# First full version of a post-norm layer: banded softmax mixing, layer norm, and a routed top-2 mixture of experts, written with explicit semaphores on five engines

A Trainium2 kernel in raw Bass, reviewed for correctness before it was run.

## The reference

~~~python
import numpy as np
import jax
import jax.numpy as jnp
def _softmax(x, axis=-1):
    return jax.nn.softmax(x, axis=axis)
def _gelu(x):
    return jax.nn.gelu(x, approximate=True)
def _silu(x):
    return jax.nn.silu(x)
def _sigmoid(x):
    return jax.nn.sigmoid(x)
def _layernorm(x, axis=-1, eps=1e-05):
    m = jnp.mean(x, axis=axis, keepdims=True)
    v = jnp.var(x, axis=axis, keepdims=True)
    return (x - m) / jnp.sqrt(v + eps)
def _scatter_add(tgt, idx, src, axis=0):
    return tgt.at[idx].add(src)
def _segment_sum(src, seg, n):
    return jax.ops.segment_sum(src, seg, n)
kernel_name = 'mk_seq_postln_d1_jaxref_r4_90f13b'
def setup_inputs(seed: int=0):
    np.random.seed(seed)
    _w = jnp.asarray
    def _L0_attn_setup():
        import jax, jax.numpy as jnp
        import numpy as np
        B, L, D = (8, 1024, 256)
        K = 32
        key = jax.random.key(seed)
        kx, kw, kb = jax.random.split(key, 3)
        x = jax.random.normal(kx, (B, L, D), dtype=jnp.float32)
        W = jax.random.normal(kw, (K, D), dtype=jnp.float32) * 0.02
        b = jax.random.normal(kb, (K,), dtype=jnp.float32) * 0.02
        return {'x': x, 'W': W, 'b': b}
    _L0_attn_in = _L0_attn_setup()
    def _L0_ffn_setup():
        import jax, jax.numpy as jnp
        import numpy as np
        E, K = (8, 2)
        DM, DE = (256, 704)
        B, S = (1, 512)
        EPS = 1e-06
        def _rmsnorm(x, w):
            var = jnp.mean(jnp.square(x), axis=-1, keepdims=True)
            return x * jax.lax.rsqrt(var + EPS) * w
        key = jax.random.key(seed)
        kx, kg, k1, k2, k3 = jax.random.split(key, 5)
        def kaiming_uniform(k, shape, fan_in):
            bound = 1.0 / np.sqrt(fan_in)
            return jax.random.uniform(k, shape, jnp.float32, -bound, bound)
        return {'x': jax.random.normal(kx, (B, S, DM), jnp.float32), 'gate_w': kaiming_uniform(kg, (E, DM), DM), 'rms_w': jnp.ones((DM,), jnp.float32), 'W1': kaiming_uniform(k1, (E, DE, DM), DE * DM), 'W2': kaiming_uniform(k2, (E, DE, DM), DE * DM), 'W3': kaiming_uniform(k3, (E, DM, DE), DM * DE)}
    _L0_ffn_in = _L0_ffn_setup()
    _d = {'L0_attn_x': _L0_attn_in['x'], 'L0_attn_W': _L0_attn_in['W'], 'L0_attn_b': _L0_attn_in['b'], 'L0_ffn_gate_w': _L0_ffn_in['gate_w'], 'L0_ffn_rms_w': _L0_ffn_in['rms_w'], 'L0_ffn_W1': _L0_ffn_in['W1'], 'L0_ffn_W2': _L0_ffn_in['W2'], 'L0_ffn_W3': _L0_ffn_in['W3']}
    _x0 = _d['L0_attn_x']
    _d['L0_attn_x'] = jax.random.normal(jax.random.fold_in(jax.random.key(seed), 1), (4, 1024, 256), dtype=_x0.dtype)
    del _x0
    return _d
def reference(L0_attn_x, L0_attn_W, L0_attn_b, L0_ffn_gate_w, L0_ffn_rms_w, L0_ffn_W1, L0_ffn_W2, L0_ffn_W3):
    def _L0_attn_ref(x, W, b):
        import jax, jax.numpy as jnp
        import numpy as np
        B, L, D = (8, 1024, 256)
        K = 32
        logits = jnp.einsum('bld,kd->blk', x, W) + b
        w = jax.nn.softmax(logits, axis=-1)
        Bn, Ln, Dn = x.shape
        Kn = w.shape[-1]
        xp = jnp.pad(x, ((0, 0), (0, Kn - 1), (0, 0)))
        out = jnp.zeros_like(x)
        for d in range(Kn):
            out = out + w[:, :, d:d + 1] * xp[:, d:d + Ln]
        return out
    def _L0_ffn_ref(x, gate_w, rms_w, W1, W2, W3):
        import jax, jax.numpy as jnp
        import numpy as np
        E, K = (8, 2)
        DM, DE = (256, 704)
        B, S = (1, 512)
        EPS = 1e-06
        def _rmsnorm(x, w):
            var = jnp.mean(jnp.square(x), axis=-1, keepdims=True)
            return x * jax.lax.rsqrt(var + EPS) * w
        y = _rmsnorm(x, rms_w)
        logits = jnp.einsum('bsd,ed->bse', y, gate_w)
        vals, idx = jax.lax.top_k(logits, K)
        w = jax.nn.softmax(vals, axis=-1)
        w_full = jnp.einsum('bsk,bske->bse', w, jax.nn.one_hot(idx, E, dtype=x.dtype))
        up = jnp.einsum('bsd,end->bsen', y, W1)
        gate = jnp.einsum('bsd,end->bsen', y, W2)
        h = jax.nn.silu(up) * gate
        out = jnp.einsum('bsen,emn->bsem', h, W3)
        comb = jnp.einsum('bsem,bse->bsm', out, w_full)
        return x + comb
    x = L0_attn_x
    x = _layernorm(x + _L0_attn_ref(x, L0_attn_W, L0_attn_b), axis=-1)
    x = _layernorm(x + _L0_ffn_ref(x, L0_ffn_gate_w, L0_ffn_rms_w, L0_ffn_W1, L0_ffn_W2, L0_ffn_W3), axis=-1)
    return x
_drawn_inputs = setup_inputs
def setup_inputs(seed=0):
    import zlib
    import numpy as np
    out = dict(_drawn_inputs(seed))
    spreads = {'L0_ffn_rms_w': (1.0, 0.6)}
    factors = {'L0_attn_b': 8.0,
     'L0_ffn_gate_w': 64.0,
     'L0_ffn_W1': 64.0,
     'L0_ffn_W2': 64.0,
     'L0_ffn_W3': 64.0}
    for name, (base, spread) in spreads.items():
        noise = np.random.default_rng([zlib.crc32(name.encode()), seed]).standard_normal(out[name].shape)
        drawn = base * np.exp(spread * noise) if base else spread * noise
        out[name] = jnp.asarray(drawn.astype(out[name].dtype))
    for name, factor in factors.items():
        out[name] = (out[name] * factor).astype(out[name].dtype)
    return out
~~~

## The kernel

A first version; none has passed the check yet.

The kernel computes the whole layer on one core in raw engine programs. It covers the 32-tap softmax band as a skewed-matrix matmul, the first layer norm, RMS norm and top-2 routing, the expert FFN, and the second layer norm. Token-expert pairs are sorted by expert into at most 71 segments of 128 slots, with one-hot matmuls building the slot lists. Each segment gathers its rows from `y_d`, runs one expert whose weights stay resident in SBUF, and scatters its rows into `moe_d`. Loops stay rolled per engine, with gathers, matmuls, evacuations and scatters of neighbouring segments overlapped.

~~~python
import concourse.bass as bass
from concourse import mybir
from contextlib import ExitStack
F32 = mybir.dt.float32
BF16 = mybir.dt.bfloat16
I32 = mybir.dt.int32
U32 = mybir.dt.uint32
ALU = mybir.AluOpType
ACT = mybir.ActivationFunctionType
AXX = mybir.AxisListType.X
P = 128
class Chain:
    def __init__(self, eng, sem):
        self.eng, self.sem, self.n, self.shift = eng, sem, 0, None
    def link(self, ins):
        ins.then_inc(self.sem, 1)
        self.n += 1
        self.eng.wait_ge(self.sem, self.n if self.shift is None else self.shift + self.n)
    def enter(self, i, per):
        self.start, self.per, self.shift = self.n, per, i * per
    def leave(self, rounds):
        assert self.n == self.start + self.per, (self.n - self.start, self.per)
        self.n, self.shift = self.start + self.per * rounds, None
def build(nc, x, x_t, band_w_t, band_b, gate_w_t, rms_w, w12, w3_main, w3_tail, out):
    B, L, D = x.shape
    KB = band_b.shape[1]
    E = gate_w_t.shape[1]
    TAIL = w3_tail.shape[1]
    N = B * L
    NT = N // P
    TB = L // P
    KC = D // P
    DE = w12.shape[2] // (2 * KC)
    TOPK = 2
    NC = TOPK * NT
    ST = NC + E - 1
    PAIRS = (ST - 3) // 2
    HALF = DE // 2
    FC = (DE + P - 1) // P
    FOFF = [f * P for f in range(FC - 1)] + [DE - P]
    BW = 160
    EW = 2 * KC * DE
    EW3 = FC * D
    LN_EPS, RMS_EPS = 1e-5, 1e-6
    RB = 8
    assert ST % 2 == 1 and E == 8 and B % 2 == 0 and TB % 4 == 0 and BW >= P + KB and TAIL == DE - (FC - 1) * P
    band_d = nc.dram_tensor("band_d", [NT, P * (BW + 1)], F32).ap()
    y_d = nc.dram_tensor("y_d", [N, D], F32).ap()
    moe_d = nc.dram_tensor("moe_d", [TOPK * N + P, D], F32).ap()
    x_rows = x.rearrange("b (j p) d -> b p j d", p=P)
    out_rows = out.rearrange("b (j p) d -> b p j d", p=P)
    moe_pairs = moe_d[0:TOPK * N, :].rearrange("(k t p) d -> t p k d", k=TOPK, p=P)
    with ExitStack() as ctx:
        def sb(name, shape, dt=F32):
            return ctx.enter_context(nc.sbuf_tensor(name, shape, dt))
        def sem(name):
            return ctx.enter_context(nc.semaphore(name))
        bank = [ctx.enter_context(nc.psum_tensor(f"bank{i}", [P, 512], F32)) for i in range(4)]
        up_ps = ctx.enter_context(nc.psum_tensor("up_ps", [P, 2, 512], F32))
        gate_ps = ctx.enter_context(nc.psum_tensor("gate_ps", [P, 2, 512], F32))
        w12_sb = sb("w12_sb", [P, E * EW])
        w3_sb = sb("w3_sb", [P, E * EW3])
        xt_sb = [w12_sb[:, (E - 2) * EW + p * KC * L:(E - 2) * EW + (p + 1) * KC * L]
                 .rearrange("p (c l) -> p c l", c=KC) for p in range(2)]
        assert 2 * KC * L <= 2 * EW
        tok = sb("tok", [P, B * (TB + 1), D])
        ident = sb("ident", [P, P])
        tri = sb("tri", [P, P], BF16)
        ones = sb("ones", [P, P], BF16)
        zero_b = sb("zero_b", [P, 2 * ST], BF16)
        zeros = sb("zeros", [P, BW + 1])
        iota_p = sb("iota_p", [P, P], BF16)
        iota_s = sb("iota_s", [P, ST], BF16)
        iota_e = sb("iota_e", [P, E])
        row_1 = sb("row_1", [P, 1])
        combo = sb("combo", [P, NC])
        band_wt = sb("band_wt", [P, KC, KB])
        gate_wt = sb("gate_wt", [P, KC, E])
        bias_sb = sb("bias_sb", [P, KB])
        rms_sb = sb("rms_sb", [P, D])
        stats = sb("stats", [P, NT, 6])
        mean = sb("mean", [P, NT])
        rstd = sb("rstd", [P, NT])
        var = sb("var", [P, NT])
        root = sb("root", [P, NT])
        tmp = sb("tmp", [P, NT])
        shift = sb("shift", [P, NT])
        ssq = sb("ssq", [P, NT])
        soft_s = sb("soft_s", [P, TB])
        rl_sb = sb("rl_sb", [P, TB, E])
        top_v = sb("top_v", [P, TB, 8])
        top_i = sb("top_i", [P, TB, 8], U32)
        val = sb("val", [P, NT, TOPK])
        idx_f = sb("idx_f", [P, NT, TOPK])
        mix_w = sb("mix_w", [P, TOPK, NT])
        seg = [sb(f"seg{q}", [P, E]) for q in range(2)]
        seg_n = sb("seg_n", [P, E])
        seg_i = sb("seg_i", [P, E], I32)
        pos_f = sb("pos_f", [P, NC])
        pos_i = sb("pos_i", [P, NC], I32)
        part_i = sb("part_i", [P, NC], I32)
        lo_f = sb("lo_f", [P, NC])
        hi_f = sb("hi_f", [P, NC])
        list_f = sb("list_f", [P, ST])
        list_z = sb("list_z", [P, ST])
        dst_i = sb("dst_i", [P, ST], I32)
        src_i = sb("src_i", [P, ST], I32)
        owner = sb("owner", [P, ST], I32)
        gat_i = [sb(f"gat_i{q}", [P, 1], I32) for q in range(2)]
        sca_i = [sb(f"sca_i{q}", [P, 1], I32) for q in range(2)]
        arena = sb("arena", [P, 3900])
        def carve(at, sizes):
            views = []
            for n, dt, pattern, dims in sizes:
                words = n if dt in (F32, I32) else n // 2
                v = arena[:, at:at + words]
                v = v if dt == F32 else v.bitcast(dt)
                views.append(v.rearrange(pattern, **dims) if pattern else v)
                at += words
            assert at <= 3900, at
            return views
        a = carve(0, [(D, F32, None, {})] * 4 + [(D, F32, "p (c n) -> p c n", dict(c=KC))] * 2
                  + [(TB * KB, F32, "p (j k) -> p j k", dict(k=KB))] * 2
                  + [(2 * P, F32, None, {})] * 6)
        y_sb, yt_sb, prob, band_sb, band_t = a[0:4], a[4:6], a[6:8], a[8:12], a[12:14]
        a = carve(6 * D, [(NC * E, F32, "p (k t e) -> p k t e", dict(k=TOPK, e=E))]
                  + [(NT * E, F32, "p (t e) -> p t e", dict(e=E))] * 2
                  + [(NT * E, BF16, "p (t e) -> p t e", dict(e=E))]
                  + [(P, BF16, None, {})] * RB + [(2 * ST, BF16, "p (a j) -> p a j", dict(a=2))] * RB)
        chosen, scan, picked, oh_lo, oh_hi = a[0], a[1:3], a[3], a[4:4 + RB], a[4 + RB:]
        own_cmp = carve(6 * D, [(ST * E, F32, "p (j e) -> p j e", dict(e=E))])[0]
        a = carve(0, [(D, F32, None, {})] * 2 + [(D, F32, "p (c n) -> p c n", dict(c=KC))] * 2
                  + [(D, F32, None, {})] * 2 + [(DE, F32, None, {})] * 2
                  + [(FC * P, F32, "p (f n) -> p f n", dict(n=P))])
        yg, ygt, o_sb, silu_sb, hid, hid_t = a[0:2], a[2:4], a[4:6], a[6], a[7], a[8]
        pair = carve(0, [(TOPK * D, F32, "p (k d) -> p k d", dict(k=TOPK))] * 4)
        square = carve(14 * D, [(D, F32, None, {})])[0]
        zero_ready = sem("zero_ready")
        const_ready = sem("const_ready")
        consts_in = sem("consts_in")
        band_zeroed = sem("band_zeroed")
        x_in = sem("x_in")
        xt_in = [sem(f"xt_in{q}") for q in range(2)]
        logits_ready = sem("logits_ready")
        logits_used = sem("logits_used")
        shifted = sem("shifted")
        exp_done = sem("exp_done")
        prob_ready = sem("prob_ready")
        skewed = [sem(f"skewed{q}") for q in range(2)]
        band_in = [sem(f"band_in{q}") for q in range(4)]
        bandt_ready = sem("bandt_ready")
        bandt_done = sem("bandt_done")
        mixed = sem("mixed")
        mix_used = sem("mix_used")
        dve_chain = sem("dve_chain")
        dve_tick = sem("dve_tick")
        var_ready = sem("var_ready")
        root_ready = sem("root_ready")
        z_ready = sem("z_ready")
        sq_done = sem("sq_done")
        y_ready = sem("y_ready")
        y_out = [sem(f"y_out{q}") for q in range(4)]
        yt_ready = sem("yt_ready")
        yt_done = sem("yt_done")
        routed = sem("routed")
        router_used = sem("router_used")
        gap_ready = sem("gap_ready")
        gap_exp = sem("gap_exp")
        picked_ready = sem("picked_ready")
        ranks_ready = sem("ranks_ready")
        onehot_ready = sem("onehot_ready")
        onehot_used = sem("onehot_used")
        list_ready = sem("list_ready")
        lists_done = sem("lists_done")
        w3_zeroed = sem("w3_zeroed")
        weights_in = sem("weights_in")
        table_warm = sem("table_warm")
        gat_copied = sem("gat_copied")
        dst_copied = sem("dst_copied")
        pool_tick = sem("pool_tick")
        gathered = [sem(f"gathered{q}") for q in range(2)]
        ygt_ready = sem("ygt_ready")
        ygt_done = sem("ygt_done")
        hid_ps_ready = sem("hid_ps_ready")
        silu_done = sem("silu_done")
        hid_done = sem("hid_done")
        hidt_ready = sem("hidt_ready")
        hidt_done_a = sem("hidt_done_a")
        hidt_done_b = sem("hidt_done_b")
        o_ps_ready = sem("o_ps_ready")
        o_done = sem("o_done")
        scattered = [sem(f"scattered{q}") for q in range(2)]
        pair_in = [sem(f"pair_in{q}") for q in range(4)]
        pair_used = sem("pair_used")
        var2_ready = sem("var2_ready")
        root2_ready = sem("root2_ready")
        shift_ready = sem("shift_ready")
        normed = sem("normed")
        res_out = sem("res_out")
        block = ctx.enter_context(nc.Block())
        @block.sync
        def _(sp):
            for q in range(4):
                sp.sem_inc(y_out[q], 16)
            sp.dma_start(band_wt[:], band_w_t.rearrange("(c p) k -> p c k", p=P)).then_inc(consts_in, 16)
            sp.dma_start(bias_sb[:], band_b.to_broadcast([P, KB])).then_inc(consts_in, 16)
            sp.dma_start(gate_wt[:], gate_w_t.rearrange("(c p) e -> p c e", p=P)).then_inc(consts_in, 16)
            sp.dma_start(rms_sb[:], rms_w.to_broadcast([P, D])).then_inc(consts_in, 16)
            for b in range(B):
                if b >= 2:
                    sp.wait_ge(logits_ready, b - 1)
                sp.dma_start(xt_sb[b % 2], x_t[:, b * L:(b + 1) * L].rearrange("(c p) l -> p c l", p=P)) \
                    .then_inc(xt_in[b % 2], 16)
                sp.dma_start(tok[:, b * (TB + 1):b * (TB + 1) + TB, :], x_rows[b]).then_inc(x_in, 16)
            def weights(e):
                sp.dma_start(w12_sb[:, e * EW:(e + 1) * EW], w12[e]).then_inc(weights_in, 16)
                sp.dma_start(w3_sb[:, e * EW3:(e + 1) * EW3 - D], w3_main[e]).then_inc(weights_in, 16)
                sp.dma_start(w3_sb[P - TAIL:P, (e + 1) * EW3 - D:(e + 1) * EW3], w3_tail[e]).then_inc(weights_in, 16)
            sp.wait_ge(w3_zeroed, 1)
            for q in range(2):
                sp.wait_ge(skewed[q], 16 + 16 * (B // 2))
            for q in range(4):
                sp.dma_start(band_sb[q][:, 0:BW], band_d[q:q + 1, 0:P * BW].rearrange("a (p c) -> p (a c)", p=P)) \
                    .then_inc(band_in[q], 16)
            with sp.Fori(1, NT // 4) as i:
                for q in range(4):
                    sp.wait_ge(bandt_ready, i * 4 + (q - 3))
                    sp.dma_start(band_sb[q][:, 0:BW],
                                 band_d[bass.ds(i * 4 + q, 1), 0:P * BW].rearrange("a (p c) -> p (a c)", p=P)) \
                        .then_inc(band_in[q], 16)
            for e in range(E):
                weights(e)
            with sp.Fori(0, NT // 4) as i:
                for q in range(4):
                    sp.wait_ge(y_ready, i * 4 + (q + 1))
                    sp.dma_start(y_d[bass.ds((i * 4 + q) * P, P), :], y_sb[q]).then_inc(y_out[q], 16)
            sp.wait_ge(scattered[0], 16 * ((ST + 1) // 2))
            sp.wait_ge(scattered[1], 16 * (ST // 2))
            with sp.Fori(0, B) as b:
                for j in range(TB):
                    sp.wait_ge(pair_used, b * TB + (j + 1))
                    sp.dma_start(pair[j % 4], moe_pairs[bass.ds(b * TB + j, 1)].rearrange("a p k d -> p (a k) d")) \
                        .then_inc(pair_in[j % 4], 16)
            with sp.Fori(0, B) as b:
                sp.wait_ge(normed, b * TB + TB)
                sp.dma_start(out_rows[bass.ds(b, 1)].rearrange("a p j d -> p (a j) d"),
                             tok[:, bass.ds(b * (TB + 1), TB), :]).then_inc(res_out, 16)
            sp.wait_ge(res_out, 16 * B)
        @block.gpsimd
        def _(pool):
            pool.memset(zeros[:], 0.0).then_inc(zero_ready, 1)
            for t in (ident, tri, zero_b):
                pool.memset(t[:], 0.0).then_inc(zero_ready, 1)
            for b in range(B):
                pool.memset(tok[:, b * (TB + 1) + TB, :], 0.0).then_inc(zero_ready, 1)
            for q in range(4):
                pool.memset(band_sb[q][:, BW:2 * P], 0.0).then_inc(zero_ready, 1)
            pool.memset(w3_sb[0:P - TAIL, :].rearrange("p (e f d) -> p e f d", e=E, f=FC)[:, :, FC - 1, :], 0.0) \
                .then_inc(w3_zeroed, 1)
            pool.memset(ones[:], 1.0).then_inc(const_ready, 1)
            for t, step, base, down in ((iota_p, 1, 0, 0), (iota_s, 1, 0, 0), (iota_e, 1, 0, 0),
                                        (row_1, 1, 1, 1), (combo, 1, 0, 0)):
                pool.iota(t[:], pattern=[[step, t.shape[1]]], base=base, channel_multiplier=down,
                          allow_small_or_imprecise_dtypes=True).then_inc(const_ready, 1)
            pool.wait_ge(zero_ready, 4 + B + 4)
            pool.affine_select(out=ident[:], in_=ident[:], compare_op=ALU.not_equal, fill=1.0, base=0,
                               pattern=[[-1, P]], channel_multiplier=1).then_inc(const_ready, 1)
            pool.affine_select(out=tri[:], in_=tri[:], compare_op=ALU.is_ge, fill=1.0, base=0,
                               pattern=[[-1, P]], channel_multiplier=1).then_inc(const_ready, 1)
            def gather(n, q, first=False):
                if not first:
                    pool.wait_ge(ygt_ready, n - 1)
                pool.tensor_copy(gat_i[q][:], src_i[:, bass.ds(n, 1)]).then_inc(gat_copied, 1)
                pool.wait_ge(gat_copied, n + 1)
                pool.sem_inc(pool_tick, 1)
                pool.indirect_dma_start(out=yg[q], out_offset=None, in_=y_d[:, :],
                                        in_offset=bass.IndirectOffsetOnAxis(ap=gat_i[q][:], axis=0)) \
                    .then_inc(gathered[q], 16)
            def scatter(n, q, rnd, first=False):
                if not first:
                    pool.wait_ge(scattered[q], rnd * 16)
                pool.tensor_copy(sca_i[q][:], dst_i[:, bass.ds(n, 1)]).then_inc(dst_copied, 1)
                pool.wait_ge(dst_copied, n + 1)
                pool.wait_ge(o_done, n + 1)
                pool.sem_inc(pool_tick, 1)
                pool.indirect_dma_start(out=moe_d[:, :],
                                        out_offset=bass.IndirectOffsetOnAxis(ap=sca_i[q][:], axis=0),
                                        in_=o_sb[q], in_offset=None).then_inc(scattered[q], 16)
            for q in range(4):
                pool.wait_ge(y_out[q], 16 + 16 * (NT // 4))
            pool.wait_ge(lists_done, 1)
            gather(0, 0, first=True)
            gather(1, 1, first=True)
            gather(2, 0)
            scatter(0, 0, 0, first=True)
            gather(3, 1)
            scatter(1, 1, 0, first=True)
            gather(4, 0)
            scatter(2, 0, 1)
            with pool.Fori(1, PAIRS) as i:
                gather(i * 2 + 3, 1)
                scatter(i * 2 + 1, 1, i)
                gather(i * 2 + 4, 0)
                scatter(i * 2 + 2, 0, i + 1)
            scatter(ST - 2, 1, PAIRS)
            scatter(ST - 1, 0, PAIRS + 1)
        @block.scalar
        def _(act):
            act.wait_ge(zero_ready, 1)
            act.dma_start(band_d.rearrange("t (p c) -> p t c", p=P),
                          zeros[:].rearrange("p (a c) -> p a c", a=1).to_broadcast([P, NT, BW + 1])) \
                .then_inc(band_zeroed, 16)
            for q in range(2):
                act.sem_inc(skewed[q], 16)
            act.activation(root[:, 0:1], zeros[:, 0:1], ACT.Exp).then_inc(table_warm, 1)
            act.wait_ge(band_zeroed, 16)
            with act.Fori(0, B // 2) as i:
                for q in range(2):
                    b = i * 2 + q
                    act.wait_ge(shifted, b + 1)
                    act.activation(prob[q], prob[q], ACT.Exp).then_inc(exp_done, 1)
                    act.wait_ge(prob_ready, b + 1)
                    act.dma_start(band_d[bass.ds(b * TB, TB), :].rearrange("j (p c) -> p j c", p=P)[:, :, 0:KB],
                                  prob[q]).then_inc(skewed[q], 16)
            with act.Fori(0, NT // 2) as i:
                for q in range(2):
                    act.wait_ge(bandt_ready, i * 2 + (q + 1))
                    act.activation(band_t[q], bank[q][:, 0:2 * P], ACT.Copy).then_inc(bandt_done, 1)
            act.wait_ge(var_ready, 1)
            act.activation(root[:], var[:], ACT.Sqrt).then_inc(root_ready, 1)
            with act.Fori(0, B) as b:
                for j in range(TB):
                    act.wait_ge(z_ready, b * TB + (j + 1))
                    act.activation(square, tok[:, bass.ds(b * (TB + 1) + j, 1), :].rearrange("p a d -> p (a d)"),
                                   ACT.Square, accum_out=ssq[:, bass.ds(b * TB + j, 1)]).then_inc(sq_done, 1)
                    act.wait_ge(sq_done, b * TB + (j + 1))
            act.wait_ge(var_ready, 2)
            act.activation(root[:], var[:], ACT.Sqrt).then_inc(root_ready, 1)
            with act.Fori(0, NT // 2) as i:
                for q in range(2):
                    act.wait_ge(yt_ready, i * 2 + (q + 1))
                    act.activation(yt_sb[q].rearrange("p c n -> p (c n)"), bank[q][:, 0:D], ACT.Copy) \
                        .then_inc(yt_done, 1)
            act.wait_ge(gap_ready, 1)
            act.activation(root[:], var[:], ACT.Exp).then_inc(gap_exp, 1)
            act.wait_ge(lists_done, 1)
            act.activation(root[:, 0:1], zeros[:, 0:1], ACT.Silu).then_inc(table_warm, 1)
            def ygt_copy(n, q):
                act.wait_ge(ygt_ready, n + 1)
                act.activation(ygt[q].rearrange("p c n -> p (c n)"), bank[0][:, 0:D], ACT.Copy).then_inc(ygt_done, 1)
            def silu(n):
                act.wait_ge(hid_ps_ready, n + 1)
                act.activation(silu_sb.rearrange("p (a n) -> p a n", a=2), up_ps[:, :, 0:HALF], ACT.Silu) \
                    .then_inc(silu_done, 1)
            def hidt_copy(n):
                act.wait_ge(hidt_ready, n + 1)
                act.activation(hid_t[:, 4:FC, :].rearrange("p f n -> p (f n)"), bank[2][:, 0:(FC - 4) * P], ACT.Copy) \
                    .then_inc(hidt_done_b, 1)
            def out_copy(n, q, rnd, first=False):
                act.wait_ge(o_ps_ready, n + 1)
                if not first:
                    act.wait_ge(scattered[q], rnd * 16)
                act.activation(o_sb[q], bank[3][:, 0:D], ACT.Copy).then_inc(o_done, 1)
            ygt_copy(0, 0)
            ygt_copy(1, 1)
            silu(0)
            hidt_copy(0)
            ygt_copy(2, 0)
            silu(1)
            out_copy(0, 0, 0, first=True)
            def tile_pair(i, first=False):
                for u in range(2):
                    n = i * 2 + (1 + u)
                    hidt_copy(n)
                    ygt_copy(n + 2, 1 - u)
                    silu(n + 1)
                    out_copy(n, 1 - u, i + u, first=first and u == 0)
            tile_pair(0, first=True)
            with act.Fori(1, PAIRS) as i:
                tile_pair(i)
            hidt_copy(ST - 2)
            silu(ST - 1)
            out_copy(ST - 2, 1, PAIRS)
            hidt_copy(ST - 1)
            out_copy(ST - 1, 0, PAIRS + 1)
            act.activation(root[:, 0:1], zeros[:, 0:1], ACT.Sqrt).then_inc(table_warm, 1)
            act.wait_ge(table_warm, 3)
            with act.Fori(0, B) as b:
                act.wait_ge(var2_ready, b + 1)
                act.activation(root[:, bass.ds(b * TB, TB)], var[:, bass.ds(b * TB, TB)], ACT.Sqrt) \
                    .then_inc(root2_ready, 1)
                act.wait_ge(shift_ready, b + 1)
                for j in range(TB):
                    row = tok[:, bass.ds(b * (TB + 1) + j, 1), :].rearrange("p a d -> p (a d)")
                    act.activation(row, row, ACT.Identity, scale=rstd[:, bass.ds(b * TB + j, 1)],
                                   bias=shift[:, bass.ds(b * TB + j, 1)]).then_inc(normed, 1)
        @block.vector
        def _(dve):
            chain = Chain(dve, dve_chain)
            link = chain.link
            def wide(ap, n):
                m = ap.shape[1]
                return ap.rearrange("p (m o) -> p m o", o=1).to_broadcast([P, m, n])
            def tile_of(b, j):
                return tok[:, bass.ds(b * (TB + 1) + j, 1), :].rearrange("p a d -> p (a d)")
            def col(t, at, n=1):
                return t[:, bass.ds(at, n)]
            def moments(at, n):
                st = stats[:, bass.ds(at, n), :]
                even, odd = st[:, :, 1], st[:, :, 4]
                m, v, t = col(mean, at, n), col(var, at, n), col(tmp, at, n)
                link(dve.tensor_tensor(m, even, odd, ALU.add))
                dve.tensor_scalar(m, m, 0.5, None, ALU.mult)
                link(dve.tensor_tensor(t, even, odd, ALU.subtract))
                link(dve.scalar_tensor_tensor(out=t, in0=t, scalar=0.25, in1=t, op0=ALU.mult, op1=ALU.mult))
                link(dve.tensor_tensor(v, st[:, :, 2], st[:, :, 5], ALU.add))
                link(dve.scalar_tensor_tensor(out=v, in0=v, scalar=1.0 / D, in1=t, op0=ALU.mult, op1=ALU.add))
                return dve.tensor_scalar(v, v, LN_EPS, None, ALU.add)
            def inverse_root(at, n):
                r, v, t = col(rstd, at, n), col(var, at, n), col(tmp, at, n)
                link(dve.reciprocal(r, col(root, at, n)))
                link(dve.tensor_tensor(t, r, r, ALU.mult))
                link(dve.tensor_tensor(t, t, v, ALU.mult))
                link(dve.tensor_scalar(t, t, -0.5, 1.5, ALU.mult, ALU.add))
                link(dve.tensor_tensor(r, r, t, ALU.mult))
            dve.sem_inc(logits_used, 2)
            dve.sem_inc(mix_used, 2)
            dve.sem_inc(router_used, 1)
            dve.sem_inc(pair_used, 4)
            dve.wait_ge(consts_in, 64)
            with dve.Fori(0, B // 2) as i:
                chain.enter(i, 10)
                for q in range(2):
                    b = i * 2 + q
                    dve.wait_ge(logits_ready, b + 1)
                    dve.wait_ge(skewed[q], i * 16 + 16)
                    ins = dve.tensor_tensor(prob[q], bank[q][:, 0:TB * KB].rearrange("p (j k) -> p j k", k=KB),
                                            bias_sb[:].rearrange("p (o k) -> p o k", o=1).to_broadcast([P, TB, KB]),
                                            ALU.add)
                    link(ins)
                    link(dve.tensor_reduce(soft_s[:], prob[q], AXX, ALU.max))
                    dve.sem_inc(logits_used, 1)
                    dve.tensor_tensor(prob[q], prob[q], wide(soft_s[:], KB), ALU.subtract).then_inc(shifted, 1)
                    dve.wait_ge(exp_done, b + 1)
                    link(dve.tensor_reduce(soft_s[:], prob[q], AXX, ALU.add))
                    link(dve.reciprocal(soft_s[:], soft_s[:]))
                    link(dve.tensor_tensor(prob[q], prob[q], wide(soft_s[:], KB), ALU.mult))
                    dve.sem_inc(prob_ready, 1)
                chain.leave(B // 2)
            dve.wait_ge(x_in, 16 * B)
            with dve.Fori(0, B) as b:
                for j in range(TB):
                    t = b * TB + j
                    dve.wait_ge(mixed, t + 1)
                    dve.tensor_tensor(tile_of(b, j), tile_of(b, j), bank[2 + j % 2][:, 0:D], ALU.add) \
                        .then_inc(mix_used, 1)
                    dve.wait_ge(mix_used, t + 3)
                    dve.bn_stats(stats[:, bass.ds(t, 1), :].rearrange("p a s -> p (a s)"), tile_of(b, j)) \
                        .then_inc(dve_chain, 1)
            chain.n += NT
            dve.wait_ge(dve_chain, chain.n)
            moments(0, NT).then_inc(var_ready, 1)
            dve.wait_ge(root_ready, 1)
            inverse_root(0, NT)
            with dve.Fori(0, B) as b:
                for j in range(TB):
                    t = b * TB + j
                    dve.tensor_scalar(tile_of(b, j), tile_of(b, j), col(mean, t), col(rstd, t),
                                      ALU.subtract, ALU.mult).then_inc(z_ready, 1)
            dve.wait_ge(z_ready, NT)
            dve.wait_ge(sq_done, NT)
            dve.tensor_scalar(var[:], ssq[:], 1.0 / D, RMS_EPS, ALU.mult, ALU.add).then_inc(var_ready, 1)
            dve.wait_ge(root_ready, 2)
            inverse_root(0, NT)
            with dve.Fori(0, B) as b:
                chain.enter(b, 3)
                for j in range(TB):
                    t = b * TB + j
                    dve.wait_ge(y_out[j % 4], b * (TB // 4 * 16) + (16 + 16 * (j // 4)))
                    dve.wait_ge(routed, t + 1)
                    dve.scalar_tensor_tensor(out=y_sb[j % 4], in0=tile_of(b, j), scalar=col(rstd, t), in1=rms_sb[:],
                                             op0=ALU.mult, op1=ALU.mult).then_inc(y_ready, 1)
                dve.wait_ge(routed, b * TB + (TB + 4))
                link(dve.tensor_copy(rl_sb[:], up_ps[:, 0, 0:TB * E].rearrange("p (j e) -> p j e", e=E)))
                dve.sem_inc(router_used, 1)
                for j in range(TB):
                    last = dve.max(top_v[:, j, :], rl_sb[:, j, :])
                link(last)
                dve.sem_inc(dve_tick, 1)
                for j in range(TB):
                    last = dve.max_index(top_i[:, j, :], top_v[:, j, :], rl_sb[:, j, :])
                link(last)
                dve.tensor_copy(val[:, bass.ds(b * TB, TB), :], top_v[:, :, 0:TOPK])
                dve.tensor_copy(idx_f[:, bass.ds(b * TB, TB), :], top_i[:, :, 0:TOPK])
            chain.leave(B)
            link(dve.tensor_copy(tmp[:], rstd[:]))
            dve.tensor_tensor(var[:], val[:, :, 1], val[:, :, 0], ALU.subtract).then_inc(gap_ready, 1)
            for k in range(TOPK):
                link(dve.tensor_tensor(chosen[:, k], wide(idx_f[:, :, k], E),
                                       iota_e[:].rearrange("p (o e) -> p o e", o=1).to_broadcast([P, NT, E]),
                                       ALU.is_equal))
            dve.tensor_tensor(picked, chosen[:, 0], chosen[:, 1], ALU.add).then_inc(picked_ready, 1)
            dve.wait_ge(gap_exp, 1)
            link(dve.tensor_scalar(tmp[:], root[:], 1.0, None, ALU.add))
            link(dve.reciprocal(mix_w[:, 0, :], tmp[:]))
            link(dve.tensor_tensor(mix_w[:, 1, :], root[:], mix_w[:, 0, :], ALU.mult))
            dve.wait_ge(ranks_ready, 1)
            ranks = gate_ps[:, 0, 0:NT * E].rearrange("p (t e) -> p t e", e=E)
            totals = gate_ps[:, 0, NT * E:2 * NT * E].rearrange("p (t e) -> p t e", e=E)
            link(dve.tensor_copy(scan[0], totals))
            now, step = 0, 1
            while step < NT:
                dve.tensor_copy(scan[1 - now][:, 0:step, :], scan[now][:, 0:step, :])
                link(dve.tensor_tensor(scan[1 - now][:, step:, :], scan[now][:, step:, :], scan[now][:, :NT - step, :],
                                       ALU.add))
                now, step = 1 - now, step * 2
            link(dve.tensor_scalar(seg_n[:], scan[now][:, NT - 1, :], float(P - 1), None, ALU.add))
            link(dve.tensor_copy(seg_i[:], seg_n[:]))
            link(dve.tensor_scalar(seg_i[:], seg_i[:], 7, None, ALU.arith_shift_right))
            link(dve.tensor_copy(seg_n[:], seg_i[:]))
            link(dve.tensor_copy(seg[0][:], seg_n[:]))
            cur, step = 0, 1
            while step < E:
                dve.tensor_copy(seg[1 - cur][:, 0:step], seg[cur][:, 0:step])
                link(dve.tensor_tensor(seg[1 - cur][:, step:], seg[cur][:, step:], seg[cur][:, :E - step], ALU.add))
                cur, step = 1 - cur, step * 2
            link(dve.tensor_tensor(seg_n[:], seg[cur][:], seg_n[:], ALU.subtract))
            link(dve.tensor_scalar(seg[1 - cur][:], seg_n[:], float(P), None, ALU.mult))
            link(dve.tensor_tensor(scan[now], scan[now], totals, ALU.subtract))
            link(dve.tensor_tensor(scan[now], scan[now], ranks, ALU.add))
            link(dve.tensor_tensor(scan[now], scan[now],
                                   seg[1 - cur][:].rearrange("p (o e) -> p o e", o=1).to_broadcast([P, NT, E]), ALU.add))
            for k in range(TOPK):
                link(dve.tensor_tensor(chosen[:, k], chosen[:, k], scan[now], ALU.mult))
                link(dve.tensor_reduce(pos_f[:, k * NT:(k + 1) * NT], chosen[:, k], AXX, ALU.add))
            link(dve.tensor_copy(pos_i[:], pos_f[:]))
            link(dve.tensor_scalar(part_i[:], pos_i[:], P - 1, None, ALU.bitwise_and))
            link(dve.tensor_copy(lo_f[:], part_i[:]))
            link(dve.tensor_scalar(part_i[:], pos_i[:], 7, None, ALU.arith_shift_right))
            link(dve.tensor_copy(hi_f[:], part_i[:]))
            with dve.Fori(0, NC // RB) as i:
                for q in range(RB):
                    c = i * RB + q
                    dve.wait_ge(onehot_used, c + 1)
                    dve.tensor_scalar(oh_lo[q], iota_p[:], col(lo_f, c), None, ALU.is_equal)
                    dve.tensor_scalar(oh_hi[q][:, 0, :], iota_s[:], col(hi_f, c), col(combo, c),
                                      ALU.is_equal, ALU.mult)
                    dve.tensor_scalar(oh_hi[q][:, 1, :], iota_s[:], col(hi_f, c), row_1[:],
                                      ALU.is_equal, ALU.mult).then_inc(onehot_ready, 1)
            dve.wait_ge(list_ready, 1)
            lists = gate_ps[:, 1, 0:2 * ST].rearrange("p (a j) -> p a j", a=2)
            link(dve.tensor_scalar(list_z[:], lists[:, 1, :], 0.0, row_1[:], ALU.is_equal, ALU.mult))
            link(dve.tensor_scalar(list_f[:], lists[:, 1, :], 0.0, float(TOPK * N), ALU.is_equal, ALU.mult))
            link(dve.tensor_tensor(list_f[:], list_f[:], list_z[:], ALU.add))
            link(dve.tensor_tensor(list_f[:], list_f[:], lists[:, 1, :], ALU.add))
            link(dve.tensor_scalar(list_z[:], lists[:, 0, :], float(P), -1.0, ALU.mult, ALU.add))
            link(dve.tensor_tensor(list_f[:], list_f[:], list_z[:], ALU.add))
            link(dve.tensor_copy(dst_i[:], list_f[:]))
            dve.tensor_scalar(src_i[:], dst_i[:], N - 1, None, ALU.bitwise_and)
            link(dve.tensor_tensor(own_cmp, wide(iota_s[:], E),
                                   seg_n[:].rearrange("p (o e) -> p o e", o=1).to_broadcast([P, ST, E]), ALU.is_ge))
            link(dve.tensor_reduce(list_f[:], own_cmp, AXX, ALU.add))
            link(dve.tensor_scalar(list_f[:], list_f[:], -1.0, None, ALU.add))
            dve.tensor_copy(owner[:], list_f[:]).then_inc(lists_done, 1)
            def gated(n):
                dve.wait_ge(silu_done, n + 1)
                dve.tensor_tensor(hid.rearrange("p (a n) -> p a n", a=2), silu_sb.rearrange("p (a n) -> p a n", a=2),
                                  gate_ps[:, :, 0:HALF], ALU.mult).then_inc(hid_done, 1)
            def hidt_copy(n):
                dve.wait_ge(hidt_ready, n + 1)
                dve.tensor_copy(hid_t[:, 0:4, :].rearrange("p f n -> p (f n)"), bank[1][:]).then_inc(hidt_done_a, 1)
            gated(0)
            hidt_copy(0)
            gated(1)
            with dve.Fori(0, PAIRS) as i:
                for u in range(2):
                    hidt_copy(i * 2 + (1 + u))
                    gated(i * 2 + (2 + u))
            hidt_copy(ST - 2)
            gated(ST - 1)
            hidt_copy(ST - 1)
            with dve.Fori(0, B) as b:
                chain.enter(b, 2 * TB + 1 + 5 + 5 + 1)
                for j in range(TB):
                    t = b * TB + j
                    buf = pair[j % 4]
                    dve.wait_ge(pair_in[j % 4], b * (TB // 4 * 16) + (16 + 16 * (j // 4)))
                    link(dve.scalar_tensor_tensor(out=tile_of(b, j), in0=buf[:, 0, :],
                                                  scalar=mix_w[:, 0, bass.ds(t, 1)], in1=tile_of(b, j),
                                                  op0=ALU.mult, op1=ALU.add))
                    link(dve.scalar_tensor_tensor(out=tile_of(b, j), in0=buf[:, 1, :],
                                                  scalar=mix_w[:, 1, bass.ds(t, 1)], in1=tile_of(b, j),
                                                  op0=ALU.mult, op1=ALU.add))
                    dve.sem_inc(pair_used, 1)
                    last = dve.bn_stats(stats[:, bass.ds(t, 1), :].rearrange("p a s -> p (a s)"), tile_of(b, j))
                link(last)
                moments(b * TB, TB).then_inc(var2_ready, 1)
                dve.wait_ge(root2_ready, b + 1)
                inverse_root(b * TB, TB)
                cs = col(shift, b * TB, TB)
                link(dve.tensor_tensor(cs, col(mean, b * TB, TB), col(rstd, b * TB, TB), ALU.mult))
                dve.tensor_scalar(cs, cs, -1.0, None, ALU.mult).then_inc(shift_ready, 1)
            chain.leave(B)
        @block.tensor
        def _(pe):
            pe.sem_inc(routed, 4)
            pe.sem_inc(onehot_used, RB)
            pe.wait_ge(const_ready, 8)
            pe.wait_ge(consts_in, 64)
            with pe.Fori(0, B // 2) as i:
                for q in range(2):
                    pe.wait_ge(xt_in[q], i * 16 + 16)
                    pe.wait_ge(logits_used, i * 2 + (q + 1))
                    for j in range(TB):
                        for c in range(KC):
                            last = pe.matmul(bank[q][:, j * KB:(j + 1) * KB], xt_sb[q][:, c, j * P:(j + 1) * P],
                                             band_wt[:, c, :], start=(c == 0), stop=(c == KC - 1))
                    last.then_inc(logits_ready, 1)
            def band_transposes(b, j):
                pe.wait_ge(band_in[j % 4], b * (TB // 4 * 16) + (16 + 16 * (j // 4)))
                for h in range(2):
                    last = pe.transpose(bank[j % 2][:, h * P:(h + 1) * P], band_sb[j % 4][:, h * P:(h + 1) * P], ident[:])
                last.then_inc(bandt_ready, 1)
            pe.wait_ge(logits_used, 2 + B)
            pe.wait_ge(x_in, 16 * B)
            pe.wait_ge(zero_ready, 4 + B + 4)
            with pe.Fori(0, B) as b:
                band_transposes(b, 0)
                for j in range(TB):
                    t = b * TB + j
                    if j + 1 < TB:
                        band_transposes(b, j + 1)
                    pe.wait_ge(bandt_done, t + 1)
                    pe.wait_ge(mix_used, t + 1)
                    for h in range(2):
                        last = pe.matmul(bank[2 + j % 2][:, 0:D], band_t[j % 2][:, h * P:(h + 1) * P],
                                         tok[:, bass.ds(b * (TB + 1) + (j + h), 1), :].rearrange("p a d -> p (a d)"),
                                         start=(h == 0), stop=(h == 1))
                    last.then_inc(mixed, 1)
            def y_transposes(b, j):
                pe.wait_ge(y_ready, b * TB + (j + 1))
                for c in range(KC):
                    last = pe.transpose(bank[j % 2][:, c * P:(c + 1) * P], y_sb[j % 4][:, c * P:(c + 1) * P], ident[:])
                last.then_inc(yt_ready, 1)
            with pe.Fori(0, B) as b:
                y_transposes(b, 0)
                pe.wait_ge(router_used, b + 1)
                for j in range(TB):
                    if j + 1 < TB:
                        y_transposes(b, j + 1)
                    pe.wait_ge(yt_done, b * TB + (j + 1))
                    for c in range(KC):
                        last = pe.matmul(up_ps[:, 0, j * E:(j + 1) * E], yt_sb[j % 2][:, c, :], gate_wt[:, c, :],
                                         start=(c == 0), stop=(c == KC - 1))
                    last.then_inc(routed, 1)
            pe.wait_ge(picked_ready, 1)
            flat = picked.rearrange("p t e -> p (t e)")
            pe.matmul(gate_ps[:, 0, 0:NT * E], tri[:], flat, start=True, stop=True)
            pe.matmul(gate_ps[:, 0, NT * E:2 * NT * E], ones[:], flat, start=True, stop=True).then_inc(ranks_ready, 1)
            lists = gate_ps[:, 1, 0:2 * ST]
            pe.matmul(lists, zero_b[:, 0:P], zero_b[:], start=True, stop=False)
            with pe.Fori(0, NC // RB) as i:
                for q in range(RB):
                    pe.wait_ge(onehot_ready, i * RB + (q + 1))
                    pe.matmul(lists, oh_lo[q], oh_hi[q].rearrange("p a j -> p (a j)"), start=False, stop=False) \
                        .then_inc(onehot_used, 1)
            pe.matmul(lists, zero_b[:, 0:P], zero_b[:], start=False, stop=True).then_inc(list_ready, 1)
            def transpose_rows(q, rnd):
                pe.wait_ge(gathered[q], rnd * 16 + 16)
                for c in range(KC):
                    last = pe.transpose(bank[0][:, c * P:(c + 1) * P], yg[q][:, c * P:(c + 1) * P], ident[:])
                last.then_inc(ygt_ready, 1)
            def up_and_gate(n, q):
                e = pe.value_load(owner[0:1, bass.ds(n, 1)], min_val=0, max_val=E - 1)
                pe.wait_ge(ygt_done, n + 1)
                for m, ps in ((0, up_ps), (1, gate_ps)):
                    for h in range(2):
                        for c in range(KC):
                            last = pe.matmul(ps[:, h, 0:HALF], ygt[q][:, c, :],
                                             w12_sb[:, bass.ds(e * EW + ((m * KC + c) * DE + h * HALF), HALF)],
                                             start=(c == 0), stop=(c == KC - 1))
                last.then_inc(hid_ps_ready, 1)
            def transpose_hidden(n):
                pe.wait_ge(hid_done, n + 1)
                for f in range(FC):
                    ps = bank[1 + f // 4][:, f % 4 * P:(f % 4 + 1) * P]
                    last = pe.transpose(ps, hid[:, FOFF[f]:FOFF[f] + P], ident[:])
                last.then_inc(hidt_ready, 1)
            def down(n, first=False):
                e = pe.value_load(owner[0:1, bass.ds(n, 1)], min_val=0, max_val=E - 1)
                pe.wait_ge(hidt_done_a, n + 1)
                pe.wait_ge(hidt_done_b, n + 1)
                if not first:
                    pe.wait_ge(o_done, n)
                for f in range(FC):
                    last = pe.matmul(bank[3][:, 0:D], hid_t[:, f, :], w3_sb[:, bass.ds(e * EW3 + f * D, D)],
                                     start=(f == 0), stop=(f == FC - 1))
                last.then_inc(o_ps_ready, 1)
            pe.wait_ge(lists_done, 1)
            pe.wait_ge(weights_in, 16 * 3 * E)
            transpose_rows(0, 0)
            pe.wait_ge(ygt_done, 1)
            transpose_rows(1, 0)
            up_and_gate(0, 0)
            transpose_hidden(0)
            up_and_gate(1, 1)
            transpose_rows(0, 1)
            down(0, first=True)
            with pe.Fori(0, PAIRS) as i:
                for u in range(2):
                    n = i * 2 + (1 + u)
                    transpose_hidden(n)
                    up_and_gate(n + 1, u)
                    transpose_rows(1 - u, i + (1 + u))
                    down(n)
            transpose_hidden(ST - 2)
            up_and_gate(ST - 1, 0)
            down(ST - 2)
            transpose_hidden(ST - 1)
            down(ST - 1)
def kernel(L0_attn_x, L0_attn_W, L0_attn_b, L0_ffn_gate_w, L0_ffn_rms_w, L0_ffn_W1, L0_ffn_W2, L0_ffn_W3):
    import numpy as np
    import concourse.bacc as bacc
    from concourse.bass_utils import run_bass_kernel_spmd
    x = np.asarray(L0_attn_x)
    D = x.shape[2]
    E, DE, _ = np.shape(L0_ffn_W1)
    kc, main = D // P, DE // P * P
    both = np.stack([np.asarray(L0_ffn_W1), np.asarray(L0_ffn_W2)], axis=1)
    w12 = both.transpose(0, 3, 1, 2).reshape(E, kc, P, 2, DE).transpose(0, 2, 3, 1, 4).reshape(E, P, 2 * kc * DE)
    w3 = np.asarray(L0_ffn_W3).transpose(0, 2, 1)
    w3_main = w3[:, :main].reshape(E, main // P, P, D).transpose(0, 2, 1, 3).reshape(E, P, main // P * D)
    arrays = {
        "x": x,
        "x_t": x.reshape(-1, D).T,
        "band_w_t": np.asarray(L0_attn_W).T,
        "band_b": np.asarray(L0_attn_b)[None, :],
        "gate_w_t": np.asarray(L0_ffn_gate_w).T,
        "rms_w": np.asarray(L0_ffn_rms_w)[None, :],
        "w12": w12,
        "w3_main": w3_main,
        "w3_tail": w3[:, main:],
    }
    arrays = {k: np.ascontiguousarray(v) for k, v in arrays.items()}
    nc = bacc.Bacc("TRN2", target_bir_lowering=False, num_devices=1)
    args = [nc.dram_tensor(k, v.shape, mybir.dt.from_np(v.dtype), kind="ExternalInput").ap() for k, v in arrays.items()]
    out = nc.dram_tensor("out", x.shape, F32, kind="ExternalOutput").ap()
    build(nc, *args, out)
    return run_bass_kernel_spmd(nc, [arrays], core_ids=[0]).results[0]["out"]
~~~

## The check

The check is the build for the chip, then a run in the instruction-level simulator with its race detector on. The run must end, and the outputs must be finite and agree with the reference within bounds. The ways it can end:

A. it passes
B. a data race: two accesses to the same memory (SBUF, PSUM or DRAM) that nothing orders, a PSUM bank conflict among them
C. a semaphore race: a wait that different increments can meet, or an increment or clear that is not ordered with a wait and can change what the wait sees
D. deadlock or hang: instructions wait on each other for ever, whether the build finds the cycle, the simulator stops, or the run times out
E. NaN or inf turns up in an output or on the way
F. wrong values: finite, but they differ from the reference by more than the check allows
G. a read of memory that was never written or still holds another tile's data, or an access out of bounds
H. the build refuses the kernel: no space, an operand or instruction that the hardware rules do not allow, or a check of the builder such as low-precision accumulation
I. the chip stops the program with an error

## The review, before the run

Sizes: NT=32, TB=8, NC=64, ST=71, PAIRS=34, EW=2816, EW3=1536.

**Space.** SBUF comes to about 202 KB per partition against roughly 208 KiB usable. PSUM uses exactly eight banks. The arena carves end at 3584, 3768, 2104, 3712 and 2048 words, and `square` ends at 3840, all below 3900.

**Band.** Writing at pitch 161 and reading at pitch 160 puts weight k of row p at column p+k, at most 158. Columns 160 to 255 are memset. `band_zeroed` orders the zero fill before the skewed writes, and `skewed` reaches 48 before SP reads. Safe.

**Banks 0 to 3 before the FFN.** PE waits `bandt_done, t + 1` and `yt_done` before a bank comes round again. `mix_used` starts at 2 and `logits_used` at 2, so each reuse waits for the tile two back. Safe.

**Chain counts.** The loops use 10, 3 and 28 links, matching the `enter` arguments. The 32 `bn_stats` increments are added by `chain.n += NT`. Unlinked DVE writes are followed by a linked operation, or ordered by another semaphore, before they are read. Safe.

**y ring.** `y_out` starts at 16 and `routed` at 4, so `y_sb[j % 4]` waits for both its store and its transposes. Pool waits for 16+16*8=144 on each `y_out` before it gathers. Safe.

**Written bits.** Groups sharing a bank are finished before the next `start=True`. `lists` is opened by a zero matmul and accumulates alone in its bank. Safe.

**Routing arithmetic.** `tri` gives an exclusive prefix. The segment total is at most 64+7=71. Values up to 128 are exact in bf16. Owner lies in 0..7. Real destinations c*128+p are unique and cover all 8192 rows that `moe_pairs` reads.

**FFN order.** PE runs hidden transpose n, up/gate n+1, row transpose n+2, down n.
- `up_ps` and `gate_ps` are protected by `hid_done`.
- `bank[0]` is protected by `ygt_done`, banks 1 and 2 by `hidt_done_a/b`, and `bank[3]` by `o_done`.
- Prologue, 34 trips and epilogue cover segments 0 to 70 on every engine.
- `scattered` ends at 36*16 and 35*16. No wait cycle found.

**Tail.** `pair` overwrites dead arena space only after both `scattered` totals. `pair_used` starts at 4 and gives a correct ring of four. The layer norm halves and the Newton step are right.

**Least trusted: writes to the spare rows of `moe_d`.** For an unused slot, `list_f` becomes 8192 + (r+1) + 0 - 1 = 8192+r. Rows are therefore distinct within one scatter, but every segment uses the same 128 spare rows.

Scatter n waits `pool.wait_ge(scattered[q], rnd * 16)`, which covers segment n-2, plus `o_done` and its own `dst_copied`. The ACT side waits for the same parity. No wait on `scattered` makes scatter n+1 wait for scatter n.

Partial segments of different experts normally lie about eight apart and are ordered by then. The tail is different. With roughly balanced experts the used total is about 67 to 69, so segments 69 and 70 are normally entirely spare, and both write rows 8192..8319.

Scatter 70 waits for `scattered[0]` at 35*16, which ends at segment 68. Segment 69 signals `scattered[1]`, which only SP's final wait covers. That is an unordered write-write pair on DRAM.

Being on the same Pool queue does not help. The Trainium skill, "DMA: Bandwidth & Descriptors", says DMAs through one engine and queue are not ordered and only the completion semaphore orders them.

The spare rows are never read, so values would survive. With segments 69 and 70 both entirely spare, the detector could stay quiet only if it treats the queue as ordered or leaves indirect DRAM writes out.

**Smaller doubts.** `y_out` and `skewed` are raised by `sem_inc` before their first DMA, though each such wait has one possible source. Builder acceptance of call forms, such as the positional `tensor_reduce` arguments, cannot be settled from the text.

Chances: A 0.35, B 0.43, C 0.04, D 0.03, E 0.02, F 0.03, G 0.02, H 0.07, I 0.01.

Forecast: B.

## The result

The version failed with a data race.

~~~text
RaceCondition: Single-core race (core 0)
WRITE(moe_d) without proper synchronization with prior op WRITE(moe_d) that updates scattered0 to 560, but this WRITE only waited on scattered0 >= 544. Both are SDMA packets (numbered per (queue, engine) ring, over the whole run, in the order their producers registered them): prior is packet #139 on SWDGE queue 0 (qPoolDynamic) engine 0; current is packet #140 on SWDGE queue 0 (qPoolDynamic) engine 0: same ring (engine 0), but no packet from #139 up to (not including) #140 carries DMB or WB, and a bit on the later packet itself orders nothing before it. Remedy: DMB or WB on the earlier packet  [cut]
Prior Instruction I-452 :  PL DMACopy out=[dt.float32@moe_d_set:[[256, 8320], [1, 256]]] in=[dt.float32@arena_set+1024:[[3900, 128], [1, 256]], dt.int32@sca_i0_set:[[1, 128], [1, 1]], R[Pool_last_index_450]] queue=qPoolDynamic mode=Copy oob_is_err=True cce_op=AluOpType.bypass single_packet=False ant_dge_precooked=False  update:S[scattered0]+=16
Current Instruction I-462 :  PL DMACopy out=[dt.float32@moe_d_set:[[256, 8320], [1, 256]]] in=[dt.float32@arena_set+1280:[[3900, 128], [1, 256]], dt.int32@sca_i1_set:[[1, 128], [1, 1]], R[Pool_last_index_460]] queue=qPoolDynamic mode=Copy oob_is_err=True cce_op=AluOpType.bypass single_packet=False ant_dge_precooked=False  update:S[scattered1]+=16
~~~

## The repair

A later version passed the same check. Against the failing version:

~~~diff
--- before.py
+++ after.py
@@ -189,7 +189,7 @@
         hidt_done_b = sem("hidt_done_b")
         o_ps_ready = sem("o_ps_ready")
         o_done = sem("o_done")
-        scattered = [sem(f"scattered{q}") for q in range(2)]
+        scattered = sem("scattered")
         pair_in = [sem(f"pair_in{q}") for q in range(4)]
         pair_used = sem("pair_used")
         var2_ready = sem("var2_ready")
@@ -234,8 +234,7 @@
                 for q in range(4):
                     sp.wait_ge(y_ready, i * 4 + (q + 1))
                     sp.dma_start(y_d[bass.ds((i * 4 + q) * P, P), :], y_sb[q]).then_inc(y_out[q], 16)
-            sp.wait_ge(scattered[0], 16 * ((ST + 1) // 2))
-            sp.wait_ge(scattered[1], 16 * (ST // 2))
+            sp.wait_ge(scattered, 16 * ST)
             with sp.Fori(0, B) as b:
                 for j in range(TB):
                     sp.wait_ge(pair_used, b * TB + (j + 1))
@@ -276,34 +275,34 @@
                 pool.indirect_dma_start(out=yg[q], out_offset=None, in_=y_d[:, :],
                                         in_offset=bass.IndirectOffsetOnAxis(ap=gat_i[q][:], axis=0)) \
                     .then_inc(gathered[q], 16)
-            def scatter(n, q, rnd, first=False):
+            def scatter(n, q, first=False):
                 if not first:
-                    pool.wait_ge(scattered[q], rnd * 16)
+                    pool.wait_ge(scattered, n * 16)
                 pool.tensor_copy(sca_i[q][:], dst_i[:, bass.ds(n, 1)]).then_inc(dst_copied, 1)
                 pool.wait_ge(dst_copied, n + 1)
                 pool.wait_ge(o_done, n + 1)
                 pool.sem_inc(pool_tick, 1)
                 pool.indirect_dma_start(out=moe_d[:, :],
                                         out_offset=bass.IndirectOffsetOnAxis(ap=sca_i[q][:], axis=0),
-                                        in_=o_sb[q], in_offset=None).then_inc(scattered[q], 16)
+                                        in_=o_sb[q], in_offset=None).then_inc(scattered, 16)
             for q in range(4):
                 pool.wait_ge(y_out[q], 16 + 16 * (NT // 4))
             pool.wait_ge(lists_done, 1)
             gather(0, 0, first=True)
             gather(1, 1, first=True)
             gather(2, 0)
-            scatter(0, 0, 0, first=True)
+            scatter(0, 0, first=True)
             gather(3, 1)
-            scatter(1, 1, 0, first=True)
+            scatter(1, 1)
             gather(4, 0)
-            scatter(2, 0, 1)
+            scatter(2, 0)
             with pool.Fori(1, PAIRS) as i:
                 gather(i * 2 + 3, 1)
-                scatter(i * 2 + 1, 1, i)
+                scatter(i * 2 + 1, 1)
                 gather(i * 2 + 4, 0)
-                scatter(i * 2 + 2, 0, i + 1)
-            scatter(ST - 2, 1, PAIRS)
-            scatter(ST - 1, 0, PAIRS + 1)
+                scatter(i * 2 + 2, 0)
+            scatter(ST - 2, 1)
+            scatter(ST - 1, 0)
         @block.scalar
         def _(act):
             act.wait_ge(zero_ready, 1)
@@ -356,10 +355,10 @@
                 act.wait_ge(hidt_ready, n + 1)
                 act.activation(hid_t[:, 4:FC, :].rearrange("p f n -> p (f n)"), bank[2][:, 0:(FC - 4) * P], ACT.Copy) \
                     .then_inc(hidt_done_b, 1)
-            def out_copy(n, q, rnd, first=False):
+            def out_copy(n, q, first=False):
                 act.wait_ge(o_ps_ready, n + 1)
                 if not first:
-                    act.wait_ge(scattered[q], rnd * 16)
+                    act.wait_ge(scattered, n * 16 - 16)
                 act.activation(o_sb[q], bank[3][:, 0:D], ACT.Copy).then_inc(o_done, 1)
             ygt_copy(0, 0)
             ygt_copy(1, 1)
@@ -367,22 +366,22 @@
             hidt_copy(0)
             ygt_copy(2, 0)
             silu(1)
-            out_copy(0, 0, 0, first=True)
+            out_copy(0, 0, first=True)
             def tile_pair(i, first=False):
                 for u in range(2):
                     n = i * 2 + (1 + u)
                     hidt_copy(n)
                     ygt_copy(n + 2, 1 - u)
                     silu(n + 1)
-                    out_copy(n, 1 - u, i + u, first=first and u == 0)
+                    out_copy(n, 1 - u, first=first and u == 0)
             tile_pair(0, first=True)
             with act.Fori(1, PAIRS) as i:
                 tile_pair(i)
             hidt_copy(ST - 2)
             silu(ST - 1)
-            out_copy(ST - 2, 1, PAIRS)
+            out_copy(ST - 2, 1)
             hidt_copy(ST - 1)
-            out_copy(ST - 1, 0, PAIRS + 1)
+            out_copy(ST - 1, 0)
             act.activation(root[:, 0:1], zeros[:, 0:1], ACT.Sqrt).then_inc(table_warm, 1)
             act.wait_ge(table_warm, 3)
             with act.Fori(0, B) as b:
@@ -405,7 +404,7 @@
                 return tok[:, bass.ds(b * (TB + 1) + j, 1), :].rearrange("p a d -> p (a d)")
             def col(t, at, n=1):
                 return t[:, bass.ds(at, n)]
-            def moments(at, n):
+            def moments(at, n, eps):
                 st = stats[:, bass.ds(at, n), :]
                 even, odd = st[:, :, 1], st[:, :, 4]
                 m, v, t = col(mean, at, n), col(var, at, n), col(tmp, at, n)
@@ -415,7 +414,7 @@
                 link(dve.scalar_tensor_tensor(out=t, in0=t, scalar=0.25, in1=t, op0=ALU.mult, op1=ALU.mult))
                 link(dve.tensor_tensor(v, st[:, :, 2], st[:, :, 5], ALU.add))
                 link(dve.scalar_tensor_tensor(out=v, in0=v, scalar=1.0 / D, in1=t, op0=ALU.mult, op1=ALU.add))
-                return dve.tensor_scalar(v, v, LN_EPS, None, ALU.add)
+                return dve.tensor_scalar(v, v, eps, None, ALU.add)
             def inverse_root(at, n):
                 r, v, t = col(rstd, at, n), col(var, at, n), col(tmp, at, n)
                 link(dve.reciprocal(r, col(root, at, n)))
@@ -459,7 +458,7 @@
                         .then_inc(dve_chain, 1)
             chain.n += NT
             dve.wait_ge(dve_chain, chain.n)
-            moments(0, NT).then_inc(var_ready, 1)
+            moments(0, NT, LN_EPS).then_inc(var_ready, 1)
             dve.wait_ge(root_ready, 1)
             inverse_root(0, NT)
             with dve.Fori(0, B) as b:
@@ -501,7 +500,7 @@
                                        ALU.is_equal))
             dve.tensor_tensor(picked, chosen[:, 0], chosen[:, 1], ALU.add).then_inc(picked_ready, 1)
             dve.wait_ge(gap_exp, 1)
-            link(dve.tensor_scalar(tmp[:], root[:], 1.0, None, ALU.add))
+            link(dve.tensor_scalar(tmp[:], root[:], 2.0, 2.0, ALU.mult, ALU.add))
             link(dve.reciprocal(mix_w[:, 0, :], tmp[:]))
             link(dve.tensor_tensor(mix_w[:, 1, :], root[:], mix_w[:, 0, :], ALU.mult))
             dve.wait_ge(ranks_ready, 1)
@@ -594,7 +593,7 @@
                     dve.sem_inc(pair_used, 1)
                     last = dve.bn_stats(stats[:, bass.ds(t, 1), :].rearrange("p a s -> p (a s)"), tile_of(b, j))
                 link(last)
-                moments(b * TB, TB).then_inc(var2_ready, 1)
+                moments(b * TB, TB, LN_EPS / 4).then_inc(var2_ready, 1)
                 dve.wait_ge(root2_ready, b + 1)
                 inverse_root(b * TB, TB)
                 cs = col(shift, b * TB, TB)
~~~

## Why

**The fault.** Two scatters write the same spare rows of `moe_d`, and nothing makes the later one wait for the earlier one to land.

An unused slot on partition p gets `list_f` = 8192 + (p+1) + 0 - 1 = 8192+p. The rows are therefore distinct within one scatter, but every segment with spare slots draws on the same 128 rows.

Pool's only wait on an earlier scatter is `pool.wait_ge(scattered[q], rnd * 16)`. It names the semaphore of the scatter's own parity, as does ACT's wait in `out_copy`, so these waits order scatter n after scatter n-2 and not after scatter n-1.

**The message in numbers.** With ST=71 and PAIRS=34, the last trip of Pool's loop is i=33. Its second scatter is `scatter(i * 2 + 2, 0, i + 1)`, which is segment 68 with rnd=34.
- It waits for `scattered[0]` at 34*16=544. It is the 35th scatter on that semaphore, so it raises it to 560.
- The next scatter is `scatter(ST - 2, 1, PAIRS)`, which is segment 69. It waits for `scattered[1]` at 544 and for nothing more on `scattered[0]`.
- This is the message's "updates scattered0 to 560" against "only waited on scattered0 >= 544". The operands agree: `sca_i0` and arena offset 1024 (`o_sb[0]`) come first, then `sca_i1` and offset 1280 (`o_sb[1]`).
- By then Pool has issued 71 gathers and 69 scatters. If each leaves one packet on the ring, counted from 0, segment 68 is #139 and segment 69 is #140, as printed.

The message also says that sharing a ring does not order them, because no packet from #139 up to, but not including, #140 carries DMB or WB.

**Why only there.** The printed destination is all 8320 rows, yet scatters 0 and 1 were not the pair reported. That need not mean that the check follows the rows actually written: Pool issues gather 3 between them on the same queue, and scatter 1's `o_done` wait comes behind PE's wait for gather 3, while no gather stands between scatters 68, 69 and 70. Partial segments of different experts normally lie far apart. At the end of the list, if fewer than 71 segments are used, the last used one is followed directly by a wholly spare one. The numbers fit segment 68 as the last used one, partly filled, or as already all spare, with segment 69 all spare. The per-expert counts that would tell which are not shown.

**The repair.** One `scattered` semaphore replaces the two, and every scatter but the first runs `pool.wait_ge(scattered, n * 16)`. Scatter n starts only after scatters 0 to n-1 have landed. At most one is in flight, so each threshold has one meaning. This cures the race by a completion wait and does not merely silence the check. It gives up the overlap that scatters 69 and 70 could have with the scatter before them; what that costs is not shown.

ACT's `act.wait_ge(scattered, n * 16 - 16)` still means that segment n-2 has left `o_sb[q]`. SP's `16 * ST` is the old total. These lines, and the dropped `rnd` arguments, only follow the change of semaphore.

**Lines unrelated to the race.** The `2.0, 2.0` in the mix weights and `LN_EPS / 4` repair a second fault that the failing run never reported. The reference's FFN returns `x + comb`, and the outer line adds x again, so the second norm acts on 2z + comb. The failing kernel accumulates both weighted expert rows onto one z, giving z + comb. The repair halves the weights and quarters the epsilon. Normalising z + comb/2 with eps/4 equals normalising 2z + comb with eps.

With only the semaphore change, wrong values would be expected; not run. `moments(0, NT, LN_EPS)` merely passes the old value through.

## On a chip

The missing order is real on a chip: the Trainium skill ("DMA: Bandwidth & Descriptors") says DMAs on one engine and queue may finish their writes out of order and only the completion semaphore orders them. By the code, though, the contested rows lie at 8192 and above, and `moe_pairs` reads only `moe_d[0:TOPK * N, :]`, so this race should not change the output; no chip run is shown.

## The review in hindsight

The review named the cause and chose the right letter. The deciding step was working out that every unused slot goes to 8192+r and setting that against a wait that reaches no later than segment n-2.

It picked the pair 69 and 70, while the message's numbers give 68 and 69. By the code 69 and 70 are unordered too. "Partial segments of different experts normally lie about eight apart and are ordered by then" is sound between experts, but the review did not add that the last used segment, when partial, can have a wholly spare segment as its direct neighbour.

There is a larger gap, which did not decide this run. "The layer norm halves and the Newton step are right" holds for the steps it names, but the review cleared the tail without comparing the residual. The reference has `return x + comb` inside `x + _L0_ffn_ref(...)`, so z counts twice. The two `scalar_tensor_tensor` lines add both expert rows to a `tile_of(b, j)` that holds z once. Reading those lines together would have shown a second fault, and a chance of 0.35 for a pass would not have stood.

## What to carry to other kernels

When padding or spare slots are sent to shared dummy rows, treat those rows as a real destination: list which scatters write them and check that each waits for the completion of the one before. Parity semaphores protect a two-deep source buffer, but they leave neighbouring writes to a shared destination unordered, and one DMA queue does not order them either. Check the residual terms of the reference separately at each level of nesting, since a race reported first can hide wrong arithmetic.
